# A change to a kernel

A Trainium2 kernel in Tile for eight cores. Each change is traced through the code before it is run; then its result is given, and at the end why.

## The inputs

From the reference program:

~~~python
kernel_name = 'mk_hybrid_d1_jaxref_r4_600c7b'
~~~

The reference program's inputs, by name, type and shape, before any split over the cores:

~~~text
L0_attn_a_x: bfloat16 [8, 512, 256]
L0_attn_a_wq: bfloat16 [256, 256]
L0_attn_a_wk: bfloat16 [256, 256]
L0_attn_a_wv: bfloat16 [256, 256]
L0_attn_a_wo: bfloat16 [256, 256]
L0_attn_a_w1: bfloat16 [256, 704]
L0_attn_a_w2: bfloat16 [704, 256]
L0_attn_a_w3: bfloat16 [256, 704]
L0_attn_a_ln1_g: bfloat16 [256]
L0_attn_a_ln1_b: bfloat16 [256]
L0_attn_a_ln2_g: bfloat16 [256]
L0_attn_a_ln2_b: bfloat16 [256]
L0_attn_b_w_q: bfloat16 [256, 256]
L0_attn_b_w_k: bfloat16 [256, 256]
L0_attn_b_w_v: bfloat16 [256, 256]
L0_attn_b_w_o: bfloat16 [256, 256]
L0_ffn_gate_w: bfloat16 [8, 256]
L0_ffn_fc1_w: bfloat16 [8, 1024, 256]
L0_ffn_fc1_b: bfloat16 [8, 1, 1024]
L0_ffn_fc2_w: bfloat16 [8, 1024, 256]
L0_ffn_fc2_b: bfloat16 [8, 1, 256]
~~~

## The kernel

This version passes the check below.

~~~python
import numpy as np
import ml_dtypes
import concourse.bass as bass
import concourse.tile as tile
from concourse import mybir
from concourse.kernels.custom_comms.mesh import tile_mesh_allgather_device
F32 = mybir.dt.float32
BF = mybir.dt.bfloat16
HF = mybir.dt.float16
U32 = mybir.dt.uint32
ACT = mybir.ActivationFunctionType
OP = mybir.AluOpType
AX = mybir.AxisListType
EPS = 1e-5
NEG = -1e30
CORES = [list(range(8))]
def input_shard_spec():
    return {"L0_attn_a_x": (("core_a", "core_b", "hbm"), None, None)}
def _tables():
    hd = 16
    freqs = 1.0 / 10000.0 ** (np.arange(0, hd, 2, dtype=np.float32) / hd)
    ang = np.outer(np.arange(512, dtype=np.float32), freqs)
    c, s = np.cos(ang).T, np.sin(ang).T
    rope = np.zeros((128, 512), np.float32)
    for h in range(4):
        for i in range(8):
            rope[32 * h + 2 * i] = c[i]
            rope[32 * h + 2 * i + 1] = c[i]
            rope[32 * h + 16 + 2 * i] = -s[i]
            rope[32 * h + 16 + 2 * i + 1] = s[i]
    i = np.arange(128)[:, None]
    j = np.arange(128)[None, :]
    ninf = np.float32(NEG)
    prev = np.where(j >= i, 0.0, ninf)
    cur = np.where(j <= i, 0.0, ninf)
    allm = np.full((128, 128), ninf)
    mq0 = np.concatenate([allm, cur, prev, cur], 1)
    mq1 = np.concatenate([prev, cur, prev, cur], 1)
    mk = np.concatenate([cur.T, prev.T, cur.T, prev.T], 1)
    masks = np.concatenate([mq0, mq1, mk], 1).astype(ml_dtypes.bfloat16)
    dm = np.zeros((128, 128), np.float32)
    for h in range(4):
        for r in range(16):
            dm[32 * h + r, 32 * h + r] = 1
            dm[32 * h + 16 + r, 32 * h + r] = 1
    ident = np.eye(128, dtype=np.float32)
    triu = np.triu(np.ones((128, 128), np.float32), 1)
    bfc = np.concatenate([ident, dm, triu, np.ones((128, 128))], 1).astype(ml_dtypes.bfloat16)
    onesrow = np.zeros((128, 1), np.float32)
    onesrow[16::32] = 64.0
    before = (np.arange(8)[None, :] < np.arange(8)[:, None]).astype(np.float32)
    return rope, masks, bfc, np.concatenate([ident, onesrow], 1), before
def kernel(tc, ins, outs):
    nc = tc.nc
    PE, V, A, G = nc.tensor, nc.vector, nc.scalar, nc.gpsimd
    rope_np, masks_np, bfc_np, fc_np, before_np = _tables()
    rope_d = nc.inline_tensor(rope_np, name="t_rope")
    masks_d = nc.inline_tensor(masks_np, name="t_masks")
    bfc_d = nc.inline_tensor(bfc_np, name="t_bfc")
    fc_d = nc.inline_tensor(fc_np, name="t_fc")
    before_d = nc.inline_tensor(before_np, name="t_before")
    pid = nc.sync.partition_id()
    with (
        tc.sbuf_pool(name="const", bufs=1) as cp,
        tc.sbuf_pool(name="work", bufs=1) as wp,
        tc.psum_pool(name="psS", bufs=3) as ps_s,
        tc.psum_pool(name="psO", bufs=2) as ps_o,
    ):
        def ct(shape, dt, name):
            return cp.tile(shape, dt, name=name)
        def pss():
            return ps_s.tile([128, 2, 512], F32, name="pss")
        def pso():
            return ps_o.tile([128, 512], F32, name="pso")
        x_sb = ct([128, 4, 256], BF, "x_sb")
        nc.sync.dma_start(out=x_sb[:], in_=ins["L0_attn_a_x"][0].rearrange("(t p) d -> p t d", p=128))
        bfc = ct([128, 4, 128], BF, "bfc")
        nc.scalar.dma_start(out=bfc[:], in_=bfc_d[:, :].rearrange("p (a b) -> p a b", a=4))
        ident, dmat, triu, ones = bfc[:, 0, :], bfc[:, 1, :], bfc[:, 2, :], bfc[:, 3, :]
        fc = ct([128, 129], F32, "fc")
        nc.scalar.dma_start(out=fc[:], in_=fc_d[:, :])
        ident_f, onesrow = fc[:, 0:128], fc[:, 128:129]
        stage = ct([128, 128], BF, "stage")
        V.memset(stage[:], 0.0)
        rows = {}
        at = 0
        nc.scalar.dma_start(out=stage[0:64, :], in_=ins["L0_ffn_fc1_b"][:, 0, :].rearrange("e (t p) -> (e t) p", p=128))
        nc.scalar.dma_start(out=stage[64:80, :], in_=ins["L0_ffn_gate_w"][:, :].rearrange("e (t p) -> (e t) p", p=128))
        for n, nm in enumerate(("ln1_g", "ln1_b", "ln2_g", "ln2_b")):
            nc.scalar.dma_start(out=stage[80 + 2 * n:82 + 2 * n, :],
                                in_=ins["L0_attn_a_" + nm][:].rearrange("(t p) -> t p", p=128))
        def load_kd(name, src, cols):
            t = ct([128, 2, cols], BF, name)
            nc.sync.dma_start(out=t[:], in_=src[:, :].rearrange("(k p) c -> p k c", p=128))
            return t
        wq = load_kd("wq", ins["L0_attn_a_wq"], 256)
        wk = load_kd("wk", ins["L0_attn_a_wk"], 256)
        wv = load_kd("wv", ins["L0_attn_a_wv"], 256)
        rope = ct([128, 512], F32, "rope")
        nc.sync.dma_start(out=rope[:], in_=rope_d[:, :])
        masks = ct([128, 3, 512], BF, "masks")
        nc.sync.dma_start(out=masks[:], in_=masks_d[:, :].rearrange("p (a b) -> p a b", a=3))
        wo = load_kd("wo", ins["L0_attn_a_wo"], 256)
        w1 = load_kd("w1", ins["L0_attn_a_w1"], 704)
        w3 = load_kd("w3", ins["L0_attn_a_w3"], 704)
        w2 = ct([128, 6, 256], BF, "w2")
        nc.sync.dma_start(out=w2[:, 0:5, :], in_=ins["L0_attn_a_w2"][0:640, :].rearrange("(t p) c -> p t c", p=128))
        nc.sync.dma_start(out=w2[0:64, 5, :], in_=ins["L0_attn_a_w2"][640:704, :])
        fc1n = [wp.tile([128, 8, 256], BF, name="fc1n", bufs=2) for e in range(8)]
        fc2 = [ct([128, 8, 256], BF, f"fc2_{e}") for e in range(8)]
        for e in range(8):
            nc.sync.dma_start(out=fc1n[e][:], in_=ins["L0_ffn_fc1_w"][e].rearrange("(t p) d -> p t d", p=128))
            nc.sync.dma_start(out=fc2[e][:], in_=ins["L0_ffn_fc2_w"][e].rearrange("(t p) d -> p t d", p=128))
        b2 = ct([8, 256], BF, "b2")
        nc.sync.dma_start(out=b2[:], in_=ins["L0_ffn_fc2_b"][:, 0, :])
        bqn = wp.tile([128, 4, 256], BF, name="oT_")
        bkn = wp.tile([128, 4, 256], BF, name="osb_")
        V.memset(bqn[:], 0.0)
        V.memset(bkn[:], 0.0)
        for h in range(4):
            for t_, nm in ((bqn, "w_q"), (bkn, "w_k")):
                src = ins["L0_attn_b_" + nm][:, :].rearrange("(g h r) c -> h r g c", h=4, r=16)
                nc.sync.dma_start(out=t_[32 * h:32 * h + 16, :, :], in_=src[h])
        bvn = load_kd("bvn", ins["L0_attn_b_w_v"], 256)
        bon = load_kd("bon", ins["L0_attn_b_w_o"], 256)
        before = ct([128, 8], F32, "before")
        nc.sync.dma_start(out=before[:], in_=before_d[bass.ds(pid, 1), :].to_broadcast([128, 8]))
        ident_h = ct([128, 128], HF, "ident_h")
        V.tensor_copy(ident_h[:], ident)
        ident_h = ident_h[:]
        ident_m = ct([128, 128], BF, "ident_m")
        V.tensor_scalar(ident_m[:], ident, 1.0 / 64.0, None, OP.mult)
        ident_m = ident_m[:]
        neghalf = ct([128, 4], F32, "neghalf")
        V.memset(neghalf[:], -0.5)
        pt = pss()
        ptb = pt[:].rearrange("p a b -> p (a b)").bitcast(BF)
        PE.transpose(ptb[:, 0:128], stage[:], ident)
        svec = ct([128, 128], F32, "svec")
        V.tensor_copy(svec[:], ptb[:, 0:128])
        gateT = ct([128, 2, 8], F32, "gateT")
        V.tensor_copy(gateT[:], svec[:, 64:80].rearrange("p (e k) -> p k e", k=2))
        def transposes(dst, blocks, evac):
            n = len(blocks)
            done = 0
            while done < n:
                m = min(16, n - done)
                p = pss()
                pb = p[:].rearrange("p a b -> p (a b)").bitcast(BF)
                for i in range(m):
                    PE.transpose(pb[:, i * 128:(i + 1) * 128], blocks[done + i], ident)
                evac(dst[:, done * 128:(done + m) * 128], pb[:, 0:m * 128])
                done += m
        def acopy(o, i):
            A.copy(o, i)
        def vcopy(o, i):
            V.tensor_copy(o, i)
        def ln_stats(src, nm):
            st = wp.tile([128, 4, 6], F32, name="st_" + nm)
            mv = wp.tile([128, 4, 2], F32, name="mv_" + nm)
            for t in range(4):
                V.bn_stats(st[:, t, :], src[:, t, :])
                V.bn_aggr(mv[:, t, :], st[:, t, :])
            return mv
        def rsqrt_eps(v, nm):
            ve = wp.tile([128, 4], F32, name="ve_" + nm)
            V.tensor_scalar(ve[:], v, EPS, None, OP.add)
            r = wp.tile([128, 4], F32, name="r_" + nm)
            G.tensor_tensor(r[:], ve[:], neghalf[:], OP.pow)
            return r
        def normed(dst, src, mv, r):
            for t in range(4):
                V.tensor_scalar(dst[:, t, :], src[:, t, :], mv[:, t, 0:1], r[:, t:t + 1], OP.subtract, OP.mult)
        def to_T(src, evac2):
            for k in range(2):
                p = pso()
                pb = p[:].bitcast(HF)
                for t in range(4):
                    PE.transpose(pb[:, t * 128:(t + 1) * 128], src[:, t, k * 128:(k + 1) * 128], ident_h)
                evac2(k, pb[:, 0:512])
        bqT = ct([128, 2, 4, 128], BF, "bqT")
        bkT = ct([128, 2, 4, 128], BF, "bkT")
        bvT = ct([128, 2, 2, 128], BF, "bvT")
        boT = ct([128, 2, 2, 128], BF, "boT")
        for t_, n_, ng in ((bqT, bqn, 4), (bkT, bkn, 4), (bvT, bvn, 2), (boT, bon, 2)):
            transposes(t_[:].rearrange("p a b c -> p (a b c)"),
                       [n_[:, g, k * 128:(k + 1) * 128] for k in range(2) for g in range(ng)], vcopy)
        def attention(nm, q, k, vaug, window):
            osb = wp.tile([128, 4, 256], HF, name="osb_")
            qa = wp.tile([128, 4, 512], HF, name="qa_")
            for g in range(4):
                negm = wp.tile([128, 4, 4, 32], BF, name="negm", bufs=2)
                G.memset(negm[:], 0.0)
                for hp in range(2):
                    if window:
                        for half in range(2):
                            p = pss()
                            for hh in range(2):
                                r0 = 32 * (2 * hp + hh)
                                PE.matmul(p[:, hh, :], ident, masks[:, half, :], start=True, stop=True)
                            for tt in range(2):
                                t = 2 * half + tt
                                for hh in range(2):
                                    r0 = 32 * (2 * hp + hh)
                                    lo = max(0, t - 1)
                                    w = (t + 1 - lo) * 128
                                    PE.matmul(p[:, hh, tt * 256 + 256 - w:tt * 256 + 256],
                                              q[r0:r0 + 32, g, t * 128:(t + 1) * 128],
                                              k[r0:r0 + 32, g, lo * 128:(t + 1) * 128],
                                              start=False, stop=True, skip_group_check=True)
                            V.tensor_reduce(
                                negm[:, 2 * half:2 * half + 2, 2 * hp:2 * hp + 2, 16].rearrange("p t h -> p h t"),
                                p[:].rearrange("p h (t c) -> p h t c", t=2), AX.X, OP.max, negate=True)
                    else:
                        for t in range(4):
                            p = pss()
                            for hh in range(2):
                                r0 = 32 * (2 * hp + hh)
                                PE.matmul(p[:, hh, :], q[r0:r0 + 32, g, t * 128:(t + 1) * 128],
                                          k[r0:r0 + 32, g, :], start=True, stop=True)
                            V.tensor_reduce(negm[:, t, 2 * hp:2 * hp + 2, 16], p[:], AX.X, OP.max, negate=True)
                pn = pso()
                for t in range(4):
                    PE.matmul(pn[:, t * 128:(t + 1) * 128], negm[:, t, :, :].rearrange("p a b -> p (a b)"), ident_m,
                              start=True, stop=True)
                V.tensor_tensor(qa[:, g, :], q[:, g, :], pn[:], OP.add)
                po = pso()
                pov = po[:, 0:272].rearrange("p (t h c) -> p t h c", t=4, h=4)
                for hp in range(2):
                    prob = {}
                    nunit = 2 if window else 4
                    for u in range(nunit):
                        p = pss()
                        pr = wp.tile([128, 2, 512], HF, name="prob", bufs=6)
                        width = 384 if (window and u == 1) else 512
                        if window:
                            for hh in range(2):
                                PE.matmul(p[:, hh, 0:width], ident, masks[:, 2, 0:width], start=True, stop=True)
                            for tt in range(2):
                                s = 2 * u + tt
                                w = min(2, 4 - s) * 128
                                for hh in range(2):
                                    r0 = 32 * (2 * hp + hh)
                                    PE.matmul(p[:, hh, tt * 256:tt * 256 + w],
                                              k[r0:r0 + 32, g, s * 128:(s + 1) * 128],
                                              qa[r0:r0 + 32, g, s * 128:s * 128 + w],
                                              start=False, stop=True, skip_group_check=True)
                        else:
                            for hh in range(2):
                                r0 = 32 * (2 * hp + hh)
                                PE.matmul(p[:, hh, :], k[r0:r0 + 32, g, u * 128:(u + 1) * 128],
                                          qa[r0:r0 + 32, g, :], start=True, stop=True)
                        A.activation(pr[:, :, 0:width], p[:, :, 0:width], ACT.Exp, scale=0.25)
                        prob[u] = pr
                    for hh in range(2):
                        h = 2 * hp + hh
                        for t in range(4):
                            if window:
                                ks = ([t - 1] if t else []) + [t]
                            else:
                                ks = list(range(4))
                            for i, s in enumerate(ks):
                                if window:
                                    off = (s % 2) * 256 + (t - s) * 128
                                    lhs = prob[s // 2][:, hh, off:off + 128]
                                else:
                                    lhs = prob[s][:, hh, t * 128:(t + 1) * 128]
                                PE.matmul(pov[:, t, h, :], lhs, vaug[:, s, 4 * g + h, :],
                                          start=(i == 0), stop=(i == len(ks) - 1))
                rec = wp.tile([128, 4, 4, 1], F32, name="rec", bufs=2)
                V.reciprocal(rec[:], pov[:, :, :, 16:17])
                for t in range(4):
                    V.tensor_tensor(osb[:, t, 64 * g:64 * g + 64].rearrange("p (h c) -> p h c", h=4),
                                    pov[:, t, :, 0:16], rec[:, t, :, :].to_broadcast([128, 4, 16]), OP.mult)
            return osb
        def project_out(osb, wo_, nm):
            oT = wp.tile([128, 2, 512], HF, name="oT_")
            to_T(osb, lambda k, pb: A.copy(oT[:, k, :], pb))
            p = pss()
            pv = p[:].rearrange("p a (b c) -> p (a b) c", b=2)
            for t in range(4):
                for k in range(2):
                    PE.matmul(pv[:, t, :], oT[:, k, t * 128:(t + 1) * 128], wo_[:, k, :], start=(k == 0), stop=(k == 1))
            return pv
        def vproj(xT, w, nm):
            vaug = wp.tile([128, 4, 16, 17], HF, name="vaug_")
            G.memset(vaug[:, :, :, 16:17], 1.0)
            p = pss()
            pv = p[:].rearrange("p a (b c) -> p (a b) c", b=2)
            for t in range(4):
                for k in range(2):
                    PE.matmul(pv[:, t, :], xT[:, k, t * 128:(t + 1) * 128], w[:, k, :], start=(k == 0), stop=(k == 1))
            for t in range(4):
                A.copy(vaug[:, t, :, 0:16], pv[:, t, :].rearrange("p (h c) -> p h c", h=16))
            return vaug
        def pad_w(src, nm):
            t = ct([128, 2, 16, 32], BF, nm)
            for k in range(2):
                s = src[:, k, :].rearrange("p (h c) -> p h c", h=16)
                G.tensor_copy(t[:, k, :, 0:16], s)
                s2 = src[:, k, :].rearrange("p (h i two) -> p h i two", h=16, two=2)
                d2 = t[:, k, :, 16:32].rearrange("p h (i two) -> p h i two", two=2)
                G.tensor_copy(d2[:, :, :, 0], s2[:, :, :, 1])
                G.tensor_copy(d2[:, :, :, 1], s2[:, :, :, 0])
            return t
        wqp = pad_w(wq, "wqp")
        wkp = pad_w(wk, "wkp")
        mv = ln_stats(x_sb, "a")
        var = mv[:, :, 1]
        r1 = rsqrt_eps(var, "a1")
        v2 = wp.tile([128, 4], F32, name="v2")
        V.tensor_tensor(v2[:], r1[:], r1[:], OP.mult)
        V.tensor_tensor(v2[:], v2[:], var, OP.mult)
        r2 = rsqrt_eps(v2[:], "a2")
        V.tensor_tensor(r2[:], r2[:], r1[:], OP.mult)
        ln0 = ct([128, 4, 256], F32, "ln0")
        normed(ln0, x_sb, mv, r1)
        xa = wp.tile([128, 4, 256], HF, name="xa")
        normed(xa, x_sb, mv, r2)
        xaT = wp.tile([128, 2, 512], HF, name="xaT")
        to_T(xa, lambda k, pb: V.tensor_scalar(xaT[:, k, :], pb, svec[:, 80 + k:81 + k], svec[:, 82 + k:83 + k],
                                               OP.mult, OP.add))
        qa_ = wp.tile([128, 4, 512], HF, name="q_a")
        ka_ = wp.tile([128, 4, 512], HF, name="k_a")
        for g in range(4):
            for w, dst, isk in ((wqp, qa_, False), (wkp, ka_, True)):
                p = pso()
                for k in range(2):
                    PE.matmul(p[:], w[:, k, 4 * g:4 * g + 4, :].rearrange("p a b -> p (a b)"), xaT[:, k, :],
                              start=(k == 0), stop=(k == 1))
                tmp = wp.tile([128, 512], HF, name="rtmp", bufs=3)
                V.tensor_tensor(tmp[:], p[:], rope[:], OP.mult)
                p2 = pso()
                PE.matmul(p2[:], dmat, tmp[:], start=True, stop=True)
                if isk:
                    A.activation(dst[:, g, :], p2[:], ACT.Identity, bias=onesrow)
                else:
                    A.copy(dst[:, g, :], p2[:])
        va = vproj(xaT, wv, "a")
        osb = attention("a", qa_, ka_, va, True)
        pw = project_out(osb, wo, "a")
        hres = ct([128, 4, 256], F32, "hres")
        V.tensor_tensor(hres[:], pw, ln0[:], OP.add)
        mv = ln_stats(hres, "f")
        r = rsqrt_eps(mv[:, :, 1], "f")
        xf = wp.tile([128, 4, 256], HF, name="xa")
        normed(xf, hres, mv, r)
        xfT = wp.tile([128, 2, 512], HF, name="xaT")
        to_T(xf, lambda k, pb: V.tensor_scalar(xfT[:, k, :], pb, svec[:, 84 + k:85 + k], svec[:, 86 + k:87 + k],
                                               OP.mult, OP.add))
        xres = ct([128, 4, 256], F32, "xres")
        V.tensor_tensor(xres[:], hres[:], x_sb[:], OP.add)
        hg = wp.tile([128, 6, 512], BF, name="H", bufs=2)
        for ht in range(6):
            m = 128 if ht < 5 else 64
            p = pss()
            for i, w in enumerate((w1, w3)):
                for k in range(2):
                    PE.matmul(p[0:m, i, :], w[:, k, ht * 128:ht * 128 + m], xfT[:, k, :], start=(k == 0), stop=(k == 1))
            th = wp.tile([128, 512], F32, name="th")
            A.activation(th[0:m, :], p[0:m, 0, :], ACT.Tanh, scale=0.5)
            u = wp.tile([128, 512], F32, name="u")
            V.scalar_tensor_tensor(u[0:m, :], th[0:m, :], 1.0, p[0:m, 0, :], OP.add, OP.mult)
            V.tensor_tensor(hg[0:m, ht, :], u[0:m, :], p[0:m, 1, :], OP.mult)
        p = pss()
        pv = p[:].rearrange("p a (b c) -> p (a b) c", b=2)
        for t in range(4):
            for ht in range(6):
                m = 128 if ht < 5 else 64
                PE.matmul(pv[:, t, :], hg[0:m, ht, t * 128:(t + 1) * 128], w2[0:m, ht, :], start=(ht == 0), stop=(ht == 5))
        x1 = ct([128, 4, 256], F32, "ln0")
        V.scalar_tensor_tensor(x1[:].rearrange("p a b -> p (a b)"), pv.rearrange("p a b -> p (a b)"), 0.5,
                               xres[:].rearrange("p a b -> p (a b)"), OP.mult, OP.add)
        fc1 = [ct([128, 16, 128], BF, f"fc1_{e}") for e in range(8)]
        for e in range(8):
            transposes(fc1[e][:].rearrange("p a b -> p (a b)"),
                       [fc1n[e][:, i // 2, (i % 2) * 128:(i % 2) * 128 + 128] for i in range(16)],
                       acopy if e % 2 else vcopy)
        def moe(xin, nm):
            mv = ln_stats(xin, "m" + nm)
            r = rsqrt_eps(mv[:, :, 1], "m" + nm)
            xn = wp.tile([128, 4, 256], F32, name="xn")
            normed(xn, xin, mv, r)
            xT32 = wp.tile([128, 2, 512], F32, name="xT32")
            xT = wp.tile([128, 2, 512], HF, name="xaT")
            for k in range(2):
                p = pso()
                for t in range(4):
                    PE.transpose(p[:, t * 128:(t + 1) * 128], xn[:, t, k * 128:(k + 1) * 128], ident_f)
                A.copy(xT32[:, k, :], p[:])
                V.tensor_copy(xT[:, k, :], p[:])
            pl = pso()
            for t in range(4):
                for k in range(2):
                    PE.matmul(pl[:, t * 8:t * 8 + 8], xT32[:, k, t * 128:(t + 1) * 128], gateT[:, k, :],
                              start=(k == 0), stop=(k == 1))
            lg = wp.tile([128, 4, 8], F32, name="lg")
            V.tensor_copy(lg[:], pl[:, 0:32].rearrange("p (t e) -> p t e", t=4))
            mx = wp.tile([128, 4, 8], F32, name="mx")
            ix = wp.tile([128, 4, 8], U32, name="ix")
            for t in range(4):
                V.max(mx[:, t, :], lg[:, t, :])
                V.max_index(ix[:, t, :], mx[:, t, :], lg[:, t, :])
            ixf = wp.tile([128, 4, 8], F32, name="ixf")
            V.tensor_copy(ixf[:], ix[:])
            iota8 = wp.tile([128, 4, 8], F32, name="iota8")
            G.iota(iota8[:], [[0, 4], [1, 8]], base=0, channel_multiplier=0, allow_small_or_imprecise_dtypes=True)
            mk = wp.tile([128, 2, 4, 8], F32, name="mk")
            mkb = wp.tile([128, 2, 4, 8], BF, name="mkb")
            for j in range(2):
                V.tensor_tensor(mk[:, j, :, :], iota8[:], ixf[:, :, j:j + 1].to_broadcast([128, 4, 8]), OP.is_equal)
            V.tensor_copy(mkb[:], mk[:])
            dlt = wp.tile([128, 4], F32, name="dlt")
            V.tensor_tensor(dlt[:], mx[:, :, 1], mx[:, :, 0], OP.subtract)
            gt = wp.tile([128, 2, 4], F32, name="gt")
            A.activation(dlt[:], dlt[:], ACT.Exp)
            V.tensor_scalar(gt[:, 0, :], dlt[:], 1.0, None, OP.add)
            V.reciprocal(gt[:, 0, :], gt[:, 0, :])
            V.tensor_tensor(gt[:, 1, :], dlt[:], gt[:, 0, :], OP.mult)
            pc = pso()
            pcv = pc[:, 0:64].rearrange("p (j t e) -> p j t e", j=2, t=4)
            PE.matmul(pc[:, 0:64], triu, mkb[:].rearrange("p j t e -> p (j t e)"), start=True, stop=True)
            for s in range(1, 4):
                PE.matmul(pcv[:, :, s:4, :], ones, mkb[:, :, 0:4 - s, :], start=False, stop=True, skip_group_check=True)
            pcnt = pso()
            for t in range(4):
                PE.matmul(pcnt[:, 0:16], ones, mkb[:, :, t, :], start=(t == 0), stop=(t == 3))
            cnt = wp.tile([128, 16], F32, name="cnt" + nm)
            V.tensor_copy(cnt[:], pcnt[:, 0:16])
            allc = wp.tile([128, 8, 16], F32, name="allc" + nm)
            tile_mesh_allgather_device(tc, allc[:], cnt[:], "R p f -> S p R f", replica_groups=CORES)
            loc = wp.tile([128, 2, 4, 8], F32, name="loc")
            V.tensor_copy(loc[:], pcv)
            tmpc = wp.tile([128, 16, 8], F32, name="tmpc")
            V.tensor_tensor(tmpc[:], allc[:].rearrange("p r f -> p f r"),
                            before[:].unsqueeze(1).to_broadcast([128, 16, 8]), OP.mult)
            offs = wp.tile([128, 2, 8], F32, name="offs")
            V.tensor_reduce(offs[:].rearrange("p a b -> p (a b)"), tmpc[:], AX.X, OP.add)
            tot = wp.tile([128, 8], F32, name="tot")
            V.tensor_reduce(tot[:], allc[:, :, 0:8].rearrange("p r f -> p f r"), AX.X, OP.add)
            V.tensor_tensor(offs[:, 1, :], offs[:, 1, :], tot[:], OP.add)
            for j in range(2):
                V.tensor_tensor(loc[:, j, :, :], loc[:, j, :, :],
                                offs[:, j, :].unsqueeze(1).to_broadcast([128, 4, 8]), OP.add)
            V.scalar_tensor_tensor(loc[:].rearrange("p a b c -> p (a b c)"), loc[:].rearrange("p a b c -> p (a b c)"),
                                   1024.0, mk[:].rearrange("p a b c -> p (a b c)"), OP.is_lt, OP.mult)
            for j in range(2):
                V.tensor_tensor(loc[:, j, :, :], loc[:, j, :, :],
                                gt[:, j, :].unsqueeze(2).to_broadcast([128, 4, 8]), OP.mult)
            ge = wp.tile([128, 4, 8], F32, name="ge")
            V.tensor_tensor(ge[:], loc[:, 0, :, :], loc[:, 1, :, :], OP.add)
            geb = wp.tile([128, 4, 8], BF, name="geb")
            V.tensor_copy(geb[:], ge[:])
            geT = wp.tile([8, 512], BF, name="geT")
            pg = pso()
            pgb = pg[:].bitcast(BF)
            for t in range(4):
                PE.transpose(pgb[0:8, t * 128:(t + 1) * 128], geb[:, t, :], ident)
            V.tensor_copy(geT[:], pgb[0:8, 0:512])
            acc = ct([128, 4, 256], F32, "hres" if nm == "1" else "ln0")
            p = pss()
            pv = p[:].rearrange("p a (b c) -> p (a b) c", b=2)
            for t in range(4):
                PE.matmul(pv[:, t, :], geT[:, t * 128:(t + 1) * 128], b2[:], start=True, stop=True)
            V.tensor_tensor(acc[:], pv, xin[:], OP.add)
            for e in range(8):
                H = wp.tile([128, 8, 512], BF, name="H", bufs=2)
                for hp in range(4):
                    p = pss()
                    for i in range(2):
                        ht = 2 * hp + i
                        for k in range(2):
                            PE.matmul(p[:, i, :], fc1[e][:, 2 * ht + k, :], xT[:, k, :], start=(k == 0), stop=(k == 1))
                    for i in range(2):
                        ht = 2 * hp + i
                        bias = svec[:, e * 8 + ht:e * 8 + ht + 1]
                        if ht % 8 < 5:
                            A.activation(H[:, ht, :], p[:, i, :], ACT.Relu, bias=bias)
                        else:
                            V.tensor_scalar(H[:, ht, :], p[:, i, :], bias, 0.0, OP.add, OP.max)
                p = pss()
                pv = p[:].rearrange("p a (b c) -> p (a b) c", b=2)
                for t in range(4):
                    for ht in range(8):
                        PE.matmul(pv[:, t, :], H[:, ht, t * 128:(t + 1) * 128], fc2[e][:, ht, :],
                                  start=(ht == 0), stop=(ht == 7))
                for t in range(4):
                    V.scalar_tensor_tensor(acc[:, t, :], pv[:, t, :], ge[:, t, e:e + 1], acc[:, t, :], OP.mult, OP.add)
            return acc
        x2 = moe(x1, "1")
        mv = ln_stats(x2, "b")
        r = rsqrt_eps(mv[:, :, 1], "b")
        xb = wp.tile([128, 4, 256], HF, name="xa")
        normed(xb, x2, mv, r)
        xbT = wp.tile([128, 2, 512], HF, name="xaT")
        to_T(xb, lambda k, pb: V.tensor_copy(xbT[:, k, :], pb))
        qb_ = wp.tile([128, 4, 512], HF, name="q_a")
        kb_ = wp.tile([128, 4, 512], HF, name="k_a")
        for g in range(4):
            for w, dst, isk in ((bqT, qb_, False), (bkT, kb_, True)):
                p = pso()
                for k in range(2):
                    PE.matmul(p[:], w[:, k, g, :], xbT[:, k, :], start=(k == 0), stop=(k == 1))
                if isk:
                    A.activation(dst[:, g, :], p[:], ACT.Identity, bias=onesrow)
                else:
                    A.copy(dst[:, g, :], p[:])
        vb = vproj(xbT, bvT[:].rearrange("p a b c -> p a (b c)"), "b")
        osb = attention("b", qb_, kb_, vb, False)
        pw = project_out(osb, boT[:].rearrange("p a b c -> p a (b c)"), "b")
        x3 = ct([128, 4, 256], F32, "xres")
        V.tensor_tensor(x3[:], pw, x2[:], OP.add)
        x4 = moe(x3, "2")
        mine = wp.tile([128, 4, 256], BF, name="xa")
        V.tensor_copy(mine[:], x4[:])
        every = wp.tile([128, 8, 1024], BF, name="every")
        tile_mesh_allgather_device(tc, every[:], mine[:].rearrange("p t d -> p (t d)"), "R p f -> S p R f",
                                   replica_groups=CORES)
        for rr in range(8):
            nc.sync.dma_start(out=outs[0][rr].rearrange("(t p) d -> p t d", p=128),
                              in_=every[:, rr, :].rearrange("p (t d) -> p t d", t=4))
~~~

## The check

Each version is built for the chip and then run in the instruction-level simulator with its race detector on. The run must end, and the outputs must be finite and agree with the reference within bounds. A version can fail by a data race, a semaphore race, a deadlock, NaN or inf, wrong values, a read of memory that it has not written, or a refusal by the build. The simulator fills memory that was never written with NaN and refuses most reads of bytes that still belong to an earlier tile. Tile gives a tile its slot at its first write; tiles of one tag take their slots in the order in which the code first writes them, while other ready work may be reordered; a deadlock over slots is found when the kernel is built.

## Change 1, to the kernel above

~~~diff
--- before.py
+++ after.py
@@ -15,7 +15,8 @@
 NEG = -1e30
 CORES = [list(range(8))]
 def input_shard_spec():
-    return {"L0_attn_a_x": (("core_a", "core_b", "hbm"), None, None)}
+    cores = ("core_a", "core_b", "hbm")
+    return {"L0_attn_a_x": (cores, None, None), "L0_ffn_fc1_w": (cores, None, None)}
 def _tables():
     hd = 16
     freqs = 1.0 / 10000.0 ** (np.arange(0, hd, 2, dtype=np.float32) / hd)
@@ -36,8 +37,7 @@
     allm = np.full((128, 128), ninf)
     mq0 = np.concatenate([allm, cur, prev, cur], 1)
     mq1 = np.concatenate([prev, cur, prev, cur], 1)
-    mk = np.concatenate([cur.T, prev.T, cur.T, prev.T], 1)
-    masks = np.concatenate([mq0, mq1, mk], 1).astype(ml_dtypes.bfloat16)
+    masks = np.concatenate([mq0, mq1], 1).astype(ml_dtypes.bfloat16)
     dm = np.zeros((128, 128), np.float32)
     for h in range(4):
         for r in range(16):
@@ -64,14 +64,18 @@
         tc.sbuf_pool(name="const", bufs=1) as cp,
         tc.sbuf_pool(name="work", bufs=1) as wp,
         tc.psum_pool(name="psS", bufs=3) as ps_s,
-        tc.psum_pool(name="psO", bufs=2) as ps_o,
+        tc.psum_pool(name="psO", bufs=1) as ps_o,
     ):
         def ct(shape, dt, name):
             return cp.tile(shape, dt, name=name)
         def pss():
             return ps_s.tile([128, 2, 512], F32, name="pss")
-        def pso():
-            return ps_o.tile([128, 512], F32, name="pso")
+        turn = [0]
+        def pso(which=None):
+            if which is None:
+                turn[0] ^= 1
+                which = turn[0]
+            return ps_o.tile([128, 512], F32, name=f"pso{which}")
         x_sb = ct([128, 4, 256], BF, "x_sb")
         nc.sync.dma_start(out=x_sb[:], in_=ins["L0_attn_a_x"][0].rearrange("(t p) d -> p t d", p=128))
         bfc = ct([128, 4, 128], BF, "bfc")
@@ -96,27 +100,29 @@
         wq = load_kd("wq", ins["L0_attn_a_wq"], 256)
         wk = load_kd("wk", ins["L0_attn_a_wk"], 256)
         wv = load_kd("wv", ins["L0_attn_a_wv"], 256)
+        early = wp.tile([128, 8, 1024], BF, name="every")
+        fc1n = early[:, 2:4, :].rearrange("p a (t d) -> p (a t) d", t=4)
+        fc1t = early[:, 4:6, :].rearrange("p a b -> p (a b)")
+        bqn = early[:, 0, :].rearrange("p (g c) -> p g c", g=4)
+        bkn = early[:, 1, :].rearrange("p (g c) -> p g c", g=4)
+        nc.scalar.dma_start(out=fc1n, in_=ins["L0_ffn_fc1_w"][0].rearrange("(t p) d -> p t d", p=128))
         rope = ct([128, 512], F32, "rope")
         nc.sync.dma_start(out=rope[:], in_=rope_d[:, :])
-        masks = ct([128, 3, 512], BF, "masks")
-        nc.sync.dma_start(out=masks[:], in_=masks_d[:, :].rearrange("p (a b) -> p a b", a=3))
+        masks = ct([128, 2, 512], BF, "masks")
+        nc.sync.dma_start(out=masks[:], in_=masks_d[:, :].rearrange("p (a b) -> p a b", a=2))
         wo = load_kd("wo", ins["L0_attn_a_wo"], 256)
         w1 = load_kd("w1", ins["L0_attn_a_w1"], 704)
         w3 = load_kd("w3", ins["L0_attn_a_w3"], 704)
         w2 = ct([128, 6, 256], BF, "w2")
         nc.sync.dma_start(out=w2[:, 0:5, :], in_=ins["L0_attn_a_w2"][0:640, :].rearrange("(t p) c -> p t c", p=128))
         nc.sync.dma_start(out=w2[0:64, 5, :], in_=ins["L0_attn_a_w2"][640:704, :])
-        fc1n = [wp.tile([128, 8, 256], BF, name="fc1n", bufs=2) for e in range(8)]
         fc2 = [ct([128, 8, 256], BF, f"fc2_{e}") for e in range(8)]
         for e in range(8):
-            nc.sync.dma_start(out=fc1n[e][:], in_=ins["L0_ffn_fc1_w"][e].rearrange("(t p) d -> p t d", p=128))
             nc.sync.dma_start(out=fc2[e][:], in_=ins["L0_ffn_fc2_w"][e].rearrange("(t p) d -> p t d", p=128))
         b2 = ct([8, 256], BF, "b2")
         nc.sync.dma_start(out=b2[:], in_=ins["L0_ffn_fc2_b"][:, 0, :])
-        bqn = wp.tile([128, 4, 256], BF, name="oT_")
-        bkn = wp.tile([128, 4, 256], BF, name="osb_")
-        V.memset(bqn[:], 0.0)
-        V.memset(bkn[:], 0.0)
+        V.memset(bqn, 0.0)
+        V.memset(bkn, 0.0)
         for h in range(4):
             for t_, nm in ((bqn, "w_q"), (bkn, "w_k")):
                 src = ins["L0_attn_b_" + nm][:, :].rearrange("(g h r) c -> h r g c", h=4, r=16)
@@ -178,100 +184,129 @@
                 for t in range(4):
                     PE.transpose(pb[:, t * 128:(t + 1) * 128], src[:, t, k * 128:(k + 1) * 128], ident_h)
                 evac2(k, pb[:, 0:512])
-        bqT = ct([128, 2, 4, 128], BF, "bqT")
-        bkT = ct([128, 2, 4, 128], BF, "bkT")
-        bvT = ct([128, 2, 2, 128], BF, "bvT")
-        boT = ct([128, 2, 2, 128], BF, "boT")
-        for t_, n_, ng in ((bqT, bqn, 4), (bkT, bkn, 4), (bvT, bvn, 2), (boT, bon, 2)):
-            transposes(t_[:].rearrange("p a b c -> p (a b c)"),
-                       [n_[:, g, k * 128:(k + 1) * 128] for k in range(2) for g in range(ng)], vcopy)
-        def attention(nm, q, k, vaug, window):
+        zer = ct([128, 272], BF, "zer")
+        G.memset(zer[:], 0.0)
+        negms = [ct([128, 4, 4, 32], BF, f"negm{i}") for i in range(2)]
+        for t_ in negms:
+            G.memset(t_[:], 0.0)
+        def attention(nm, q, k, vaug, window, fills):
             osb = wp.tile([128, 4, 256], HF, name="osb_")
             qa = wp.tile([128, 4, 512], HF, name="qa_")
-            for g in range(4):
-                negm = wp.tile([128, 4, 4, 32], BF, name="negm", bufs=2)
-                G.memset(negm[:], 0.0)
-                for hp in range(2):
+            chunks = [(0, [0]), (0, [1]), (1, [0, 1]), (2, [0, 1]), (3, [0]), (3, [1])]
+            fills = list(fills)
+            pos = {}
+            pending = []
+            def max_unit(c, g, hp, u):
+                negm = negms[c % 2]
+                p = pss()
+                if window:
+                    for hh in range(2):
+                        PE.matmul(p[:, hh, :], ident, masks[:, u, :], start=True, stop=True)
+                    for tt in range(2):
+                        t = 2 * u + tt
+                        for hh in range(2):
+                            r0 = 32 * (2 * hp + hh)
+                            lo = max(0, t - 1)
+                            w = (t + 1 - lo) * 128
+                            PE.matmul(p[:, hh, tt * 256 + 256 - w:tt * 256 + 256],
+                                      q[r0:r0 + 32, g, t * 128:(t + 1) * 128],
+                                      k[r0:r0 + 32, g, lo * 128:(t + 1) * 128],
+                                      start=False, stop=True, skip_group_check=True)
+                    V.tensor_reduce(negm[:, 2 * u:2 * u + 2, 2 * hp:2 * hp + 2, 16].rearrange("p t h -> p h t"),
+                                    p[:].rearrange("p h (t c) -> p h t c", t=2), AX.X, OP.max, negate=True)
+                else:
+                    for hh in range(2):
+                        r0 = 32 * (2 * hp + hh)
+                        PE.matmul(p[:, hh, :], q[r0:r0 + 32, g, u * 128:(u + 1) * 128], k[r0:r0 + 32, g, :],
+                                  start=True, stop=True)
+                    V.tensor_reduce(negm[:, u, 2 * hp:2 * hp + 2, 16], p[:], AX.X, OP.max, negate=True)
+            def max_close(c, g, hps):
+                negm = negms[c % 2]
+                h0, nh = 2 * hps[0], 2 * len(hps)
+                r0, r1 = 32 * h0, 32 * (h0 + nh)
+                pn = pso(0)
+                for t in range(4):
+                    PE.matmul(pn[r0:r1, t * 128:(t + 1) * 128],
+                              negm[:, t, h0:h0 + nh, :].rearrange("p a b -> p (a b)"), ident_m, start=True, stop=True)
+                V.tensor_tensor(qa[r0:r1, g, :], q[r0:r1, g, :], pn[r0:r1, :], OP.add)
+            def exp_unit(g, hp, u):
+                p = pss()
+                pr = wp.tile([128, 2, 512], HF, name="prob", bufs=6)
+                width = 384 if (window and u == 1) else 512
+                if window:
+                    for tt in range(2):
+                        s = 2 * u + tt
+                        w = min(2, 4 - s) * 128
+                        for hh in range(2):
+                            r0 = 32 * (2 * hp + hh)
+                            PE.matmul(p[:, hh, tt * 256:tt * 256 + w], k[r0:r0 + 32, g, s * 128:(s + 1) * 128],
+                                      qa[r0:r0 + 32, g, s * 128:s * 128 + w], start=True, stop=True)
+                else:
+                    for hh in range(2):
+                        r0 = 32 * (2 * hp + hh)
+                        PE.matmul(p[:, hh, :], k[r0:r0 + 32, g, u * 128:(u + 1) * 128], qa[r0:r0 + 32, g, :],
+                                  start=True, stop=True)
+                A.activation(pr[:, :, 0:width], p[:, :, 0:width], ACT.Exp, scale=0.25)
+                if window:
+                    v = pr[:].rearrange("p h (t b c) -> p h t b c", t=2, b=2)
+                    cur, prv = v[:, :, :, 0, :], v[:, :, 0:2 - u, 1, :]
+                    G.affine_select(out=cur, in_=cur, pattern=[[0, 2], [0, 2], [1, 128]], compare_op=OP.is_ge,
+                                    fill=0.0, base=0, channel_multiplier=-1)
+                    G.affine_select(out=prv, in_=prv, pattern=[[0, 2], [0, 2 - u], [-1, 128]], compare_op=OP.is_ge,
+                                    fill=0.0, base=0, channel_multiplier=1)
+                pending.append(lambda: pv_unit(g, hp, u, pr))
+            def pv_unit(g, hp, u, pr):
+                if g not in pos:
+                    po = pso(1)
+                    pos[g] = po[:, 0:272].rearrange("p (t h c) -> p t h c", t=4, h=4)
+                    PE.matmul(po[:, 0:272], ident, zer[:], start=True, stop=True)
+                pov = pos[g]
+                for hh in range(2):
+                    h = 2 * hp + hh
                     if window:
-                        for half in range(2):
-                            p = pss()
-                            for hh in range(2):
-                                r0 = 32 * (2 * hp + hh)
-                                PE.matmul(p[:, hh, :], ident, masks[:, half, :], start=True, stop=True)
-                            for tt in range(2):
-                                t = 2 * half + tt
-                                for hh in range(2):
-                                    r0 = 32 * (2 * hp + hh)
-                                    lo = max(0, t - 1)
-                                    w = (t + 1 - lo) * 128
-                                    PE.matmul(p[:, hh, tt * 256 + 256 - w:tt * 256 + 256],
-                                              q[r0:r0 + 32, g, t * 128:(t + 1) * 128],
-                                              k[r0:r0 + 32, g, lo * 128:(t + 1) * 128],
-                                              start=False, stop=True, skip_group_check=True)
-                            V.tensor_reduce(
-                                negm[:, 2 * half:2 * half + 2, 2 * hp:2 * hp + 2, 16].rearrange("p t h -> p h t"),
-                                p[:].rearrange("p h (t c) -> p h t c", t=2), AX.X, OP.max, negate=True)
+                        jobs = [(t, s, (s % 2) * 256 + (t - s) * 128)
+                                for s in (2 * u, 2 * u + 1) for t in (s, s + 1) if t < 4]
                     else:
-                        for t in range(4):
-                            p = pss()
-                            for hh in range(2):
-                                r0 = 32 * (2 * hp + hh)
-                                PE.matmul(p[:, hh, :], q[r0:r0 + 32, g, t * 128:(t + 1) * 128],
-                                          k[r0:r0 + 32, g, :], start=True, stop=True)
-                            V.tensor_reduce(negm[:, t, 2 * hp:2 * hp + 2, 16], p[:], AX.X, OP.max, negate=True)
-                pn = pso()
-                for t in range(4):
-                    PE.matmul(pn[:, t * 128:(t + 1) * 128], negm[:, t, :, :].rearrange("p a b -> p (a b)"), ident_m,
-                              start=True, stop=True)
-                V.tensor_tensor(qa[:, g, :], q[:, g, :], pn[:], OP.add)
-                po = pso()
-                pov = po[:, 0:272].rearrange("p (t h c) -> p t h c", t=4, h=4)
-                for hp in range(2):
-                    prob = {}
-                    nunit = 2 if window else 4
-                    for u in range(nunit):
-                        p = pss()
-                        pr = wp.tile([128, 2, 512], HF, name="prob", bufs=6)
-                        width = 384 if (window and u == 1) else 512
-                        if window:
-                            for hh in range(2):
-                                PE.matmul(p[:, hh, 0:width], ident, masks[:, 2, 0:width], start=True, stop=True)
-                            for tt in range(2):
-                                s = 2 * u + tt
-                                w = min(2, 4 - s) * 128
-                                for hh in range(2):
-                                    r0 = 32 * (2 * hp + hh)
-                                    PE.matmul(p[:, hh, tt * 256:tt * 256 + w],
-                                              k[r0:r0 + 32, g, s * 128:(s + 1) * 128],
-                                              qa[r0:r0 + 32, g, s * 128:s * 128 + w],
-                                              start=False, stop=True, skip_group_check=True)
-                        else:
-                            for hh in range(2):
-                                r0 = 32 * (2 * hp + hh)
-                                PE.matmul(p[:, hh, :], k[r0:r0 + 32, g, u * 128:(u + 1) * 128],
-                                          qa[r0:r0 + 32, g, :], start=True, stop=True)
-                        A.activation(pr[:, :, 0:width], p[:, :, 0:width], ACT.Exp, scale=0.25)
-                        prob[u] = pr
-                    for hh in range(2):
-                        h = 2 * hp + hh
-                        for t in range(4):
-                            if window:
-                                ks = ([t - 1] if t else []) + [t]
-                            else:
-                                ks = list(range(4))
-                            for i, s in enumerate(ks):
-                                if window:
-                                    off = (s % 2) * 256 + (t - s) * 128
-                                    lhs = prob[s // 2][:, hh, off:off + 128]
-                                else:
-                                    lhs = prob[s][:, hh, t * 128:(t + 1) * 128]
-                                PE.matmul(pov[:, t, h, :], lhs, vaug[:, s, 4 * g + h, :],
-                                          start=(i == 0), stop=(i == len(ks) - 1))
-                rec = wp.tile([128, 4, 4, 1], F32, name="rec", bufs=2)
-                V.reciprocal(rec[:], pov[:, :, :, 16:17])
-                for t in range(4):
-                    V.tensor_tensor(osb[:, t, 64 * g:64 * g + 64].rearrange("p (h c) -> p h c", h=4),
-                                    pov[:, t, :, 0:16], rec[:, t, :, :].to_broadcast([128, 4, 16]), OP.mult)
+                        jobs = [(t, u, t * 128) for t in range(4)]
+                    for t, s, off in jobs:
+                        PE.matmul(pov[:, t, h, :], pr[:, hh, off:off + 128], vaug[:, s, 4 * g + h, :],
+                                  start=False, stop=True, skip_group_check=True)
+                if hp == 1 and u == (1 if window else 3):
+                    rec = wp.tile([128, 4, 4, 1], F32, name="rec", bufs=2)
+                    V.reciprocal(rec[:], pov[:, :, :, 16:17])
+                    V.tensor_tensor(osb[:, :, 64 * g:64 * g + 64].rearrange("p t (h c) -> p t h c", h=4),
+                                    pov[:, :, :, 0:16], rec[:].to_broadcast([128, 4, 4, 16]), OP.mult)
+            eq = []
+            close = None
+            for c in range(len(chunks) + 1):
+                mq = []
+                if c < len(chunks):
+                    g, hps = chunks[c]
+                    mq = [(c, g, hp, u) for hp in hps for u in range(2 if window else 4)]
+                n = 0
+                while mq or eq or close:
+                    if mq:
+                        max_unit(*mq.pop(0))
+                        n += 1
+                    if close and (n >= 1 or not mq):
+                        max_close(*close)
+                        cc, cg, chps = close
+                        eq += [(cg, hp, u) for hp in chps for u in range(2 if window else 4)]
+                        close = None
+                    elif eq:
+                        exp_unit(*eq.pop(0))
+                    if fills:
+                        fills.pop(0)()
+                    while len(pending) > 2:
+                        pending.pop(0)()
+                    if not mq and c < len(chunks) and not close:
+                        break
+                if c < len(chunks):
+                    close = (c,) + chunks[c]
+            for f in fills:
+                f()
+            while pending:
+                pending.pop(0)()
             return osb
         def project_out(osb, wo_, nm):
             oT = wp.tile([128, 2, 512], HF, name="oT_")
@@ -293,6 +328,10 @@
             for t in range(4):
                 A.copy(vaug[:, t, :, 0:16], pv[:, t, :].rearrange("p (h c) -> p h c", h=16))
             return vaug
+        transposes(fc1t, [fc1n[:, i // 2, (i % 2) * 128:(i % 2) * 128 + 128] for i in range(16)], acopy)
+        fc1a = ct([128, 8, 2048], BF, "fc1a")
+        tile_mesh_allgather_device(tc, fc1a[:], fc1t, "R p f -> S p R f", replica_groups=CORES)
+        fc1 = [fc1a[:, e, :].rearrange("p (a b) -> p a b", a=16) for e in range(8)]
         def pad_w(src, nm):
             t = ct([128, 2, 16, 32], BF, nm)
             for k in range(2):
@@ -322,22 +361,28 @@
                                                OP.mult, OP.add))
         qa_ = wp.tile([128, 4, 512], HF, name="q_a")
         ka_ = wp.tile([128, 4, 512], HF, name="k_a")
-        for g in range(4):
-            for w, dst, isk in ((wqp, qa_, False), (wkp, ka_, True)):
-                p = pso()
+        rtmp = {}
+        def raw(g):
+            p = pss()
+            for i, w in enumerate((wqp, wkp)):
                 for k in range(2):
-                    PE.matmul(p[:], w[:, k, 4 * g:4 * g + 4, :].rearrange("p a b -> p (a b)"), xaT[:, k, :],
+                    PE.matmul(p[:, i, :], w[:, k, 4 * g:4 * g + 4, :].rearrange("p a b -> p (a b)"), xaT[:, k, :],
                               start=(k == 0), stop=(k == 1))
-                tmp = wp.tile([128, 512], HF, name="rtmp", bufs=3)
-                V.tensor_tensor(tmp[:], p[:], rope[:], OP.mult)
-                p2 = pso()
-                PE.matmul(p2[:], dmat, tmp[:], start=True, stop=True)
-                if isk:
-                    A.activation(dst[:, g, :], p2[:], ACT.Identity, bias=onesrow)
-                else:
-                    A.copy(dst[:, g, :], p2[:])
+            rtmp[g] = wp.tile([128, 2, 512], HF, name="rtmp", bufs=2)
+            V.tensor_tensor(rtmp[g][:], p[:], rope[:].unsqueeze(1).to_broadcast([128, 2, 512]), OP.mult)
+        def rot(g):
+            p = pss()
+            for i in range(2):
+                PE.matmul(p[:, i, :], dmat, rtmp[g][:, i, :], start=True, stop=True)
+            A.copy(qa_[:, g, :], p[:, 0, :])
+            A.activation(ka_[:, g, :], p[:, 1, :], ACT.Identity, bias=onesrow)
+        raw(0)
+        raw(1)
+        rot(0)
         va = vproj(xaT, wv, "a")
-        osb = attention("a", qa_, ka_, va, True)
+        rot(1)
+        osb = attention("a", qa_, ka_, va, True,
+                        [lambda: raw(2), lambda: rot(2), lambda: raw(3), lambda: rot(3)])
         pw = project_out(osb, wo, "a")
         hres = ct([128, 4, 256], F32, "hres")
         V.tensor_tensor(hres[:], pw, ln0[:], OP.add)
@@ -371,11 +416,13 @@
         x1 = ct([128, 4, 256], F32, "ln0")
         V.scalar_tensor_tensor(x1[:].rearrange("p a b -> p (a b)"), pv.rearrange("p a b -> p (a b)"), 0.5,
                                xres[:].rearrange("p a b -> p (a b)"), OP.mult, OP.add)
-        fc1 = [ct([128, 16, 128], BF, f"fc1_{e}") for e in range(8)]
-        for e in range(8):
-            transposes(fc1[e][:].rearrange("p a b -> p (a b)"),
-                       [fc1n[e][:, i // 2, (i % 2) * 128:(i % 2) * 128 + 128] for i in range(16)],
-                       acopy if e % 2 else vcopy)
+        bqT = ct([128, 2, 4, 128], BF, "bqT")
+        bkT = ct([128, 2, 4, 128], BF, "bkT")
+        bvT = ct([128, 2, 2, 128], BF, "bvT")
+        boT = ct([128, 2, 2, 128], BF, "boT")
+        for t_, n_, ng in ((bqT, bqn, 4), (bkT, bkn, 4), (bvT, bvn, 2), (boT, bon, 2)):
+            transposes(t_[:].rearrange("p a b c -> p (a b c)"),
+                       [n_[:, g, k * 128:(k + 1) * 128] for k in range(2) for g in range(ng)], vcopy)
         def moe(xin, nm):
             mv = ln_stats(xin, "m" + nm)
             r = rsqrt_eps(mv[:, :, 1], "m" + nm)
@@ -496,17 +543,16 @@
         to_T(xb, lambda k, pb: V.tensor_copy(xbT[:, k, :], pb))
         qb_ = wp.tile([128, 4, 512], HF, name="q_a")
         kb_ = wp.tile([128, 4, 512], HF, name="k_a")
-        for g in range(4):
-            for w, dst, isk in ((bqT, qb_, False), (bkT, kb_, True)):
-                p = pso()
+        def qk_b(g):
+            p = pss()
+            for i, w in enumerate((bqT, bkT)):
                 for k in range(2):
-                    PE.matmul(p[:], w[:, k, g, :], xbT[:, k, :], start=(k == 0), stop=(k == 1))
-                if isk:
-                    A.activation(dst[:, g, :], p[:], ACT.Identity, bias=onesrow)
-                else:
-                    A.copy(dst[:, g, :], p[:])
+                    PE.matmul(p[:, i, :], w[:, k, g, :], xbT[:, k, :], start=(k == 0), stop=(k == 1))
+            A.copy(qb_[:, g, :], p[:, 0, :])
+            A.activation(kb_[:, g, :], p[:, 1, :], ACT.Identity, bias=onesrow)
+        qk_b(0)
         vb = vproj(xbT, bvT[:].rearrange("p a b c -> p a (b c)"), "b")
-        osb = attention("b", qb_, kb_, vb, False)
+        osb = attention("b", qb_, kb_, vb, False, [lambda: qk_b(1), lambda: qk_b(2), lambda: qk_b(3)])
         pw = project_out(osb, boT[:].rearrange("p a b c -> p a (b c)"), "b")
         x3 = ct([128, 4, 256], F32, "xres")
         V.tensor_tensor(x3[:], pw, x2[:], OP.add)
~~~

### Trace

1. The hunks, in order.
- `input_shard_spec` also shards `L0_ffn_fc1_w` over the eight cores.
- Table `mk` goes; `masks` shrinks from three rows to two.
- `psO`: bufs 2 becomes two tags, `pso0` and `pso1`, bufs 1 each.
- `early` (tag `every`, [128,8,1024] bf16) holds `bqn`, `bkn`, `fc1n` and `fc1t`; the per-expert `fc1n` loads go.
- `attention` is rewritten: persistent `negms`, `zer`, a chunk loop, `affine_select`, deferred PV and `fills`.
- `fc1a` is filled by one transpose batch and an allgather.
- `raw`/`rot` replace the rope loop; the `bqT`..`boT` transposes move after `x1`; `qk_b` replaces the second projection loop.

2. Sharded weight. `ins["L0_ffn_fc1_w"][0]` is this core's expert, [1024,256], viewed as [128,8,256]. `early[:, 2:4, :]` is 2×1024, and `"p a (t d) -> p (a t) d"` with t=4 gives [128,8,256]. Block i is (i//2, i%2), so slot 2·ht+k holds tile ht, half k, which `fc1[e][:, 2 * ht + k, :]` reads. Does rank order equal expert order? `x` is sharded by the same tuple and `outs[0][rr]` reads gathered rows by rank in the passing code, so rank e supplies expert e.

3. The four views of `early` occupy indices 0, 1, 2:4 and 4:6 and are disjoint. Writers come before readers: the scalar DMA into `fc1n`; memset plus DMA into `bqn` and `bkn`; `acopy` into `fc1t`. `transposes` slices `dst[:, ...]` and `n_[:, g, ...]`, which works on views. The moved transposes need rows 16–31 of each head to be zero, and `V.memset(bqn, 0.0)` still writes them.

4. Slot reuse of tag `every`. Could a faster peer write its final rows into this core's slot while `early` is still read? A peer sends `x4` only after receiving this core's second counts. Those come from `x3`, which needs attention b, hence `bqT` and `bkT`, the last local reads. The sends of `fc1t` are covered as well: each receiver needs that expert in moe 1, before it sends its second counts. The dependency chain orders the bytes.

5. By data nothing orders the new allgather before the first counts gather, since `x1` does not need `fc1a`; in the passing version the gathers followed each other by data. Their sources and destinations differ. The helper's semaphores are in no printed line, so nothing is concluded from them.

6. Space. PSUM: 3×4096 + 2048 + 2048 = 16384 bytes, exactly the 16 KiB per partition that the Trainium skill gives for PSUM. SBUF: `fc1n` −8192, `masks` −1024, `zer` +544, `rtmp` from 3×1024 to 2×2048 (+1024), `fc1a` equal to eight `fc1_e`, `negm` neutral. The total shrinks.

7. Does any max unit read q/k of a group before its fill is emitted? Window case, c=0: trip 1 emits max(0,0,0) and `raw(2)`; trip 2 emits max(0,0,1) and `rot(2)`, then breaks. c=1: max, close of chunk 0, `raw(3)`; then max, exp, `rot(3)`. Group 2 first appears at c=3, so all is written. Attention b: c=0 has four max units and its first three trips emit `qk_b(1..3)`. `rtmp` with 2 slots: `raw(2)` takes the slot that `rot(0)` has read.

8. `negms` parity. Chunk 2 writes `negms[0]`; chunk 0's close was emitted in c=1. Chunk 3 writes `negms[1]`; chunk 1's close was in c=2, after its first max unit. Columns other than 16 stay zero from the one memset. For chunk 1, `max_close` has h0=2, nh=2, so M=64 into `pn[64:128, ...]`; q, qa and pn all start at partition 64. Each `start=True` matmul is complete in itself and only r0:r1 is read. Both halves of `qa` for group 0 are closed before their own exp units enter `eq`.

9. Queue counts, window: `eq` holds 3 after chunk 1's close, reaches 0 at the end of c=2, and is 5 entering c=6; the close makes 7, and the loop drains them. `while len(pending) > 2` leaves at most three `prob` tiles live, against six slots. `pso1` for group g+1 is first written after group g's final reciprocal and multiply, because pending is FIFO and `eq` rises in g. No fill uses `pso`. In moe, `pc` and `pg` share a tag, and `V.tensor_copy(loc[:], pcv)` frees `pc` before `pg` without needing anything later.

10. Masking after exp. Partition is key p, free index is query j. The current block keeps j − p ≥ 0 and the previous block keeps p − j ≥ 0, equal to the deleted `cur.T` and `prev.T`. For u=1, width 384 leaves columns 384:512 unwritten; `prv` is cut to `0:2 - u` and `cur` covers 0:128 and 256:384, so nothing unwritten is read. `jobs` with s=3 drops t=4. The operands are SBUF only, legal for GpSimd, and each lane keeps its own partition.

11. Unmasked scores can exceed the allowed row maximum, so could fp16 exp overflow? It needs 0.25·(s−m) above about 11. Inputs are layer-normalised; the weight scale is not printed. With scores of order one the excess is a few units. An overflowed value would also be replaced by fill 0.0 rather than multiplied. Small residual risk.

12. PV accumulation. Several groups interleave in one bank, and the Trainium skill's PSUM page warns that a second `first_mm` clears the bits of an open group. Here the only `start=True` is `PE.matmul(po[:, 0:272], ident, zer[:], ...)`, which writes zeros and sets the bits on all 272 columns; every later matmul has `start=False` and adds. Window t=1 receives s=0 and s=1, both accumulated. Column 16 sums the probabilities for `rec`. The normalising multiply has three free dimensions with one PSUM input, which is legal.

13. Exp-unit matmuls now use `start=True` on disjoint column ranges, with no accumulation after them; the second clear drops bits, not data. hh=0 and hh=1 use separate banks. `raw` reads two banks with a broadcast rope; the previous code already read two banks in one reduction.

14. No fault follows from the printed lines. The riskiest new access is the reuse of tag `every` under remote writes, closed by the second counts gather behind `x3`; next are the unmasked exp, closed by the fill, and the unseen helper. The forecast is that the version passes.

Verdict before the run: it passes the check (chance of passing: 76 in 100).

### Result

The version produced NaN or inf.

~~~text
concourse.bass_interp.WorkerFailure: Worker process crashed during simulation: 6 (exit code 1)
Worker 6 raised bass_rust.NonfiniteError: prob_381 has 512 nonfinite elements, 0.78125%
~~~

## Trying a fix

Worker 6 stops on `prob_381`: 512 nonfinite elements are 0.78125% of 65536, which is 128*2*2*128, the operand size of the `cur` select and, for `u` = 0, of `prv`. The whole tile has 131072 elements. The change removed the mask matmul in front of `ACT.Exp`, while the subtracted maximum in `qa` still covers allowed keys only. A masked score more than about 44 above that maximum makes exp(0.25*s) exceed fp16's 65504. The likely reading is that such infinities stand in `pr` when `G.affine_select` takes it. Step 11 let `fill=0.0` close this, but the fill comes after the infinities exist. A repair can bound the exponent before the fp16 write. A minimum at 40 there leaves allowed scores, near zero or below, alone. Attention b masks nothing, and moe's exponent is nonpositive.

~~~diff
--- before.py
+++ after.py
@@ -247,4 +247,6 @@
                         PE.matmul(p[:, hh, :], k[r0:r0 + 32, g, u * 128:(u + 1) * 128], qa[r0:r0 + 32, g, :],
                                   start=True, stop=True)
+                if window:
+                    V.tensor_scalar(p[:, :, 0:width], p[:, :, 0:width], 40.0, None, OP.min)
                 A.activation(pr[:, :, 0:width], p[:, :, 0:width], ACT.Exp, scale=0.25)
                 if window:
~~~

With the scores capped at 40, exp gives at most about 22026, which fp16 holds, and the selects then zero every masked element. Allowed scores lie below the cap, so the sums keep their values. The cap works in place on fp32 PSUM and adds no tile or slot. The remaining risks are that the nonfinite values have another source, since 512 is a suspiciously round count, and a later fault in the new gather that this one hid. Chance of passing: 70 in 100.

The patched version passed the check.

The pass bears out that scores more than about 44 above the subtracted maximum, at masked positions, made `prob` nonfinite. It reports no second fault in the new gather, whose helper is in lines left out. The patched version was not run on a chip. It does not show which instruction's operand was counted, nor why exactly 512. The cap cures the fault and keeps the change, at the price of one more Vector pass between matmul and exp. Adding the mask before the exp would also serve.

## Why change 1 failed

A maximum bounds only the scores it was taken over, so an exp of other scores needs its own bound, or a mask, before the result is stored in fp16. Before the change, the `mk` row of `masks` gave that bound: disallowed scores became about -1e30 and their exp 0.

On a chip (not run) only the checker objects, provided the select replaces values as its `fill=0.0` reads: overflow sits only at disallowed positions, and those are overwritten before the PV matmul.

The trace in hindsight. Step 11 named the right place and closed it wrongly: "With scores of order one the excess is a few units." No printed line bounds the scores or weights. Query 0 has only key 0 in its maximum, yet its exponentials cover 127 later keys of the same block. The step then relied on the fill, which concerns the value after `affine_select`. Step 10 compared only the positions of the mask, not the finiteness of what it masks, and step 14 repeated "closed by the fill" and so wrongly concluded that no fault follows from the printed lines. The queue counts of step 9 hold on recount.

To carry over. When a mask moves from before an exp to after it, and the subtracted maximum covers only allowed keys, bound the disallowed exponentials against the output dtype. A later fill does not keep the intermediate tile finite.
